# A change to a kernel

A Trainium2 kernel in raw Bass. Each change is traced through the code before it is run; then its result is given, and at the end why.

## The inputs

The reference program's inputs, by name, type and shape:

~~~text
L0_attn_x: float32 [1, 2048, 128]
L0_attn_Wq: float32 [128, 128]
L0_attn_bq: float32 [128]
L0_attn_Wk: float32 [128, 128]
L0_attn_bk: float32 [128]
L0_attn_Wv: float32 [128, 128]
L0_attn_bv: float32 [128]
L0_attn_q_conv: float32 [128, 4]
L0_attn_k_conv: float32 [128, 4]
L0_attn_v_conv: float32 [128, 4]
L0_attn_Wa: float32 [128, 16]
L0_attn_ba: float32 [16]
L0_attn_Wb: float32 [128, 16]
L0_attn_bb: float32 [16]
L0_attn_Wg: float32 [128, 128]
L0_attn_bg: float32 [128]
L0_attn_gn_scale: float32 [128]
L0_attn_gn_bias: float32 [128]
L0_attn_Wo: float32 [128, 128]
L0_attn_bo: float32 [128]
L0_ffn_Wr1: float32 [128, 64]
L0_ffn_br1: float32 [64]
L0_ffn_ln_scale: float32 [64]
L0_ffn_ln_bias: float32 [64]
L0_ffn_Wr2: float32 [64, 8]
L0_ffn_br2: float32 [8]
L0_ffn_W1: float32 [8, 128, 1024]
L0_ffn_b1: float32 [8, 1024]
L0_ffn_W2: float32 [8, 512, 128]
L0_ffn_b2: float32 [8, 128]
L1_attn_ln1_scale: float32 [128]
L1_attn_ln1_bias: float32 [128]
L1_attn_Wq: float32 [128, 16, 8]
L1_attn_bq: float32 [16, 8]
L1_attn_Wk: float32 [128, 16, 8]
L1_attn_bk: float32 [16, 8]
L1_attn_Wv: float32 [128, 16, 8]
L1_attn_bv: float32 [16, 8]
L1_attn_Wo: float32 [16, 8, 128]
L1_attn_bo: float32 [128]
L1_attn_ln2_scale: float32 [128]
L1_attn_ln2_bias: float32 [128]
L1_attn_W1: float32 [128, 512]
L1_attn_b1: float32 [512]
L1_attn_W2: float32 [512, 128]
L1_attn_b2: float32 [128]
L1_ffn_Win: float32 [128, 64]
L1_ffn_bin_: float32 [64]
L1_ffn_W1: float32 [64, 16]
L1_ffn_b1: float32 [64, 16]
L1_ffn_W2: float32 [64, 16]
L1_ffn_b2: float32 [64]
L1_ffn_Wout: float32 [64, 128]
L1_ffn_bout: float32 [128]
L2_attn_wq: float32 [128, 128]
L2_attn_wk: float32 [128, 128]
L2_attn_wv: float32 [128, 128]
L2_attn_wgq: float32 [128, 64]
L2_attn_wgk: float32 [128, 64]
L2_attn_wgv: float32 [128, 64]
L2_attn_r_out_w: float32 [64, 128]
L2_attn_gate_local_w: float32 [16, 8]
L2_attn_gate_remote_w: float32 [16, 8]
L2_attn_w_out: float32 [128, 128]
L2_ffn_W_r: float32 [128, 128]
L2_ffn_W_k: float32 [128, 128]
L2_ffn_W_v: float32 [128, 128]
L2_ffn_mu_r: float32 [128]
L2_ffn_mu_k: float32 [128]
L3_attn_Wq: float32 [128, 1024]
L3_attn_Wkv: float32 [128, 2048]
L3_attn_Wo: float32 [1024, 128]
L3_attn_bo: float32 [128]
L3_ffn_attn_nw: float32 [128]
L3_ffn_attn_nb: float32 [128]
L3_ffn_wg: float32 [128, 8]
L3_ffn_inter_w: float32 [8, 128, 512]
L3_ffn_inter_b: float32 [8, 512]
L3_ffn_output_w: float32 [8, 512, 128]
L3_ffn_output_b: float32 [8, 128]
L3_ffn_res_inter_w: float32 [128, 512]
L3_ffn_res_inter_b: float32 [512]
L3_ffn_res_output_w: float32 [512, 128]
L3_ffn_res_output_b: float32 [128]
L3_ffn_res_coef: float32 [128, 2]
~~~

## The kernel

This version passes the check below. Parts that the changes do not touch are left out, as marked.

~~~python
import math
from contextlib import ExitStack, contextmanager
import concourse.bass as bass
from concourse import mybir
F32 = mybir.dt.float32
ALU = mybir.AluOpType
ACT = mybir.ActivationFunctionType
AX = mybir.AxisListType
ds = bass.ds
P = 128
TOK = 2048
CH = 512
NCH = TOK // CH
NT = TOK // P
HEADS, HD = 16, 8
LN_EPS = 1e-5
class Named:
    pass
def sbuf(nc, name, shape):
    return nc.sbuf_tensor(f"{name}_{nc.next_id()}", shape, F32)
def psum(nc, name, shape):
    return nc.psum_tensor(f"{name}_{nc.next_id()}", shape, F32)
def cs(c):
    return slice(c * CH, (c + 1) * CH)
@contextmanager
def stage(nc, *signals):
    sems = [nc.alloc_semaphore(f"{name}_{nc.next_id()}") for name in signals]
    with nc.Block() as block:
        yield (block, *sems)
    nc.clear_and_free_semaphores(sems)
    nc.all_engine_barrier()
# ... lines 32 to 45 left out
    for name, rows in VECTORS.items():
# ... lines 47 to 51 left out
def constants(nc, m, inp, alloc, x_dram):
    at, tiles = row_of_vectors()
    m.at = at
    m.ident = alloc("ident", [P, P])
# ... lines 56 to 61 left out
    m.ones = alloc("ones", [P, P])
    m.cols = alloc("cols", [P, tiles * P])
    m.col = lambda name, i=0, n=P: m.cols[0:n, at[name] + i:at[name] + i + 1]
    with ExitStack() as own:
        rows = own.enter_context(sbuf(nc, "vector_rows", [P, tiles, P]))
        turned = own.enter_context(psum(nc, "vectors_turned", [P, tiles, CH]))
        with stage(nc, "rows_zeroed", "ones_set", "shaped", "rows_loaded", "vectors_turned", "cols_ready",
# ... lines 69 to 71 left out
            def _(pool):
# ... lines 73 to 84 left out
                pool.affine_select(out=blocks, in_=blocks, compare_op=ALU.is_ge, fill=0.0, base=0,
                                   pattern=[[-HD, HEADS], [0, HD]], channel_multiplier=1).then_inc(shaped, 1)
                pool.wait_ge(shaped, 3)
                pool.affine_select(out=blocks, in_=blocks, compare_op=ALU.is_ge, fill=0.0, base=HD - 1,
                                   pattern=[[HD, HEADS], [0, HD]], channel_multiplier=-1).then_inc(shaped, 1)
                pool.affine_select(out=m.hdiv[:], in_=m.hdiv[:], compare_op=ALU.is_ge, fill=0.0, base=0,
                                   pattern=[[-32, 4]], channel_multiplier=1).then_inc(shaped, 1)
                pool.wait_ge(shaped, 5)
                pool.affine_select(out=m.hdiv[:], in_=m.hdiv[:], compare_op=ALU.is_ge, fill=0.0, base=31,
                                   pattern=[[32, 4]], channel_multiplier=-1).then_inc(shaped, 1)
            def load(eng, names):
                for name in names:
                    tile, r = divmod(at[name], P)
                    src = inp[name]
                    if len(src.shape) == 2:
                        src = src.rearrange("a b -> (a b)")
# ... lines 101 to 104 left out
            def _(sp):
                sp.dma_start(m.xn[:].rearrange("p (n f) -> p n f", f=P), x_dram.rearrange("b (n p) f -> p (b n) f", p=P)).then_inc(x_loaded, 16)
                sp.wait_ge(rows_zeroed, 1)
                load(sp, list(VECTORS)[0::2])
                sp.wait_ge(x_loaded, 16)
            @block.scalar
            def _(act):
                act.wait_ge(rows_zeroed, 1)
                load(act, list(VECTORS)[1::2])
            @block.vector
            def _(dve):
                dve.memset(rows[:], 0.0).then_inc(rows_zeroed, 1)
                for t in range(tiles):
                    dve.wait_ge(vectors_turned, t + 1)
                    dve.tensor_copy(m.cols[:, t * P:(t + 1) * P], turned[:, t, 0:P]).then_inc(cols_ready, 1)
                dve.wait_ge(shaped, 6)
                dve.tensor_reduce(m.hmod[:], m.head_ones[:].rearrange("p (g i d) -> p i g d", g=4, i=4)[:, :, :, 0],
                                  AX.X, ALU.max).then_inc(cols_ready, 1)
                dve.tensor_reduce(m.eye8[:], m.ident[:].rearrange("p (h e) -> p e h", e=HD),
                                  AX.X, ALU.max).then_inc(cols_ready, 1)
            @block.tensor
            def _(pe):
                pe.wait_ge(shaped, 6)
                pe.wait_ge(rows_loaded, 16 * len(VECTORS))
                for t in range(tiles):
                    pe.transpose(turned[:, t, 0:P], rows[:, t, :], m.ident[:]).then_inc(vectors_turned, 1)
def turn_in(nc, m):
    with ExitStack() as own:
        ps = own.enter_context(psum(nc, "x_turned", [P, NCH, CH]))
        with stage(nc, "x_turned", "xT_ready") as (block, x_turned, xT_ready):
            @block.tensor
            def _(pe):
                for n in range(NT):
                    c, k = divmod(n, CH // P)
                    pe.transpose(ps[:, c, k * P:(k + 1) * P], m.xn[:, n * P:(n + 1) * P], m.ident[:]).then_inc(x_turned, 1)
            @block.vector
            def _(dve):
# ... lines 142 to 148 stand in the diff
        with stage(nc, "y_turned", "y_copied", "y_stored") as (block, y_turned, y_copied, y_stored):
            @block.tensor
            def _(pe):
                for n in range(NT):
                    c, k = divmod(n, CH // P)
# ... lines 154 to 168 stand in the diff
    w = slice(0, width)
    with ExitStack() as own:
        mean = own.enter_context(psum(nc, "ln_mean", [P, NCH, CH]))
        var = own.enter_context(psum(nc, "ln_var", [P, NCH, CH]))
        cen = own.enter_context(sbuf(nc, "ln_centered", [P, TOK]))
        work = own.enter_context(sbuf(nc, "ln_work", [P, TOK]))
        epst = own.enter_context(sbuf(nc, "ln_eps", [P, 1]))
        with stage(nc, "eps_set", "mean_ready", "centered", "squared", "var_ready", "logged", "inverted", "normed",
                   "scaled", "activated", "loaded") as (
                block, eps_set, mean_ready, centered, squared, var_ready, logged, inverted, normed, scaled, activated,
                loaded):
            @block.sync
            def _(sp):
                for tile, source in loads:
                    sp.dma_start(tile, source).then_inc(loaded, 16)
                if loads:
                    sp.wait_ge(loaded, 16 * len(loads))
            @block.tensor
            def _(pe):
                for c in range(NCH):
                    pe.matmul(mean[w, c, :], m.mean_w[w, w], src[w, cs(c)], start=True, stop=True).then_inc(mean_ready, 1)
                for c in range(NCH):
                    pe.wait_ge(squared, c + 1)
                    pe.matmul(var[w, c, :], m.mean_w[w, w], work[w, cs(c)], start=True, stop=True).then_inc(var_ready, 1)
# ... lines 193 to 226 left out
        def _(sp):
            for dst, src in loads[0::2]:
                sp.dma_start(dst, src).then_inc(loaded, 16)
            sp.wait_ge(loaded, 16 * len(loads))
        @block.scalar
        def _(act):
            for dst, src in loads[1::2]:
                act.dma_start(dst, src).then_inc(loaded, 16)
# ... lines 235 to 237 left out
    sb = lambda name, shape: own.enter_context(sbuf(nc, name, shape))
# ... lines 239 to 248 left out
def l0_project(nc, m, r, w):
    with ExitStack() as own:
        sb = lambda name, shape: own.enter_context(sbuf(nc, name, shape))
# ... lines 252 to 255 left out
        ps = own.enter_context(psum(nc, "proj", [P, 2, 4, CH]))
        tmp = sb("tmp", [P, TOK])
        sq = sb("sq", [P, 2, TOK])
        norm_eps = sb("norm_eps", [P, 1])
        QKV = ((r.q, "L0_attn_bq"), (r.k, "L0_attn_bk"), (r.bv, "L0_attn_bv"))
# ... lines 261 to 370 left out
def l0_join(nc, m, r):
    GJ = 8
    NG = NSEG // GJ
    with ExitStack() as own:
        sb = lambda name, shape: own.enter_context(sbuf(nc, name, shape))
# ... lines 376 to 378 left out
        add = own.enter_context(psum(nc, "o_carried", [P, NCH, CH]))
        Zj = r.Z[:].rearrange("p k (e j) -> p k j e", e=HD)
        WIDE = [P, GJ, HEADS, HD]
        hb = m.head_ones[:].rearrange("p (h e) -> p h e", e=HD).unsqueeze(1).to_broadcast(WIDE)
        blocks = lambda x: x.rearrange("p j (h e) -> p j h e", e=HD)
        wide = lambda x: x.unsqueeze(2).to_broadcast(WIDE)
# ... lines 385 to 448 left out
        sb = lambda name, shape: own.enter_context(sbuf(nc, name, shape))
# ... lines 450 to 453 left out
        ps = own.enter_context(psum(nc, "group_sums", [P, CH]))
# ... lines 455 to 458 left out
            def _(act):
                act.activation(sq[:], r.o[:], ACT.Square, accum_out=st[:, 1:2]).then_inc(summed, 1)
                act.wait_ge(chain, 5)
                act.activation(st[:, 4:5], st[:, 4:5], ACT.Sqrt).then_inc(std_ready, 1)
            @block.tensor
            def _(pe):
                pe.wait_ge(summed, 2)
                pe.matmul(ps[:, 0:2], m.head_ones[:], st[:, 0:2], start=True, stop=True).then_inc(over_heads, 1)
                for c in range(NCH):
                    pe.wait_ge(gated, c + 1)
                    pe.matmul(po[:, c, :], wo[:], r.o[:, cs(c)], start=True, stop=True).then_inc(projected, 1)
# ... lines 470 to 472 left out
                def link(ins):
                    n[0] += 1
                    ins.then_inc(chain, 1)
                    dve.wait_ge(chain, n[0])
# ... lines 477 to 494 left out
EXPERTS = 8
FF = 512
FT = FF // P
def expert_weights(nc, m, h, width, w, bias, k, renormalize, wT, kept=None, post=None):
    SH = [P, NT, EXPERTS]
    SQ = [P, NT, EXPERTS, EXPERTS]
    with ExitStack() as own:
        sb = lambda name, shape: own.enter_context(sbuf(nc, name, shape))
        p, sel = sb("probs", SH), sb("selected", [P, 2, NT, EXPERTS])
# ... lines 504 to 507 left out
        logits = own.enter_context(psum(nc, "router_logits", [P, NT, EXPERTS]))
        turned = own.enter_context(psum(nc, "weights_turned", [P, NCH, CH]))
# ... lines 510 to 514 left out
            def _(pool):
                pool.memset(lower[:], 1.0).then_inc(lower_set, 1)
                pool.wait_ge(lower_set, 1)
                pool.affine_select(out=lower[:], in_=lower[:], compare_op=ALU.is_gt, fill=0.0, base=0,
                                   pattern=[[1, EXPERTS], [-1, EXPERTS]], channel_multiplier=0).then_inc(lower_shaped, 1)
# ... lines 520 to 538 left out
            def _(act):
                act.wait_ge(less_max, 1)
                act.activation(p[:], p[:], ACT.Exp).then_inc(exp_ready, 1)
# ... lines 542 to 544 left out
                def link(ins):
                    n[0] += 1
                    ins.then_inc(chain, 1)
                    dve.wait_ge(chain, n[0])
# ... lines 549 to 579 left out
def expert_sum(nc, m, src, w1, w2, halves, b1, b2, wT, scan=None):
    HT = halves * FT
    with ExitStack() as own:
        sb = lambda name, shape: own.enter_context(sbuf(nc, name, shape))
# ... lines 584 to 587 left out
        hid = sb("hidden", [P, 2, FT, CH])
# ... lines 589 to 591 left out
        ups = own.enter_context(psum(nc, "up", [P, 4, CH]))
        yps = own.enter_context(psum(nc, "down", [P, 2, CH]))
# ... lines 594 to 792 left out
def layer0_router(nc, m, inp, wT, loads):
    with ExitStack() as own:
        sb = lambda name, shape: own.enter_context(sbuf(nc, name, shape))
# ... lines 796 to 800 left out
        with psum(nc, "router_up", [R, NCH, CH]) as ps, stage(nc, "up", "biased") as (block, up, biased):
            @block.tensor
            def _(pe):
                for c in range(NCH):
                    pe.matmul(ps[:, c, :], wr1[:], m.xn[:, cs(c)], start=True, stop=True).then_inc(up, 1)
            @block.scalar
            def _(act):
                for c in range(NCH):
                    act.wait_ge(up, c + 1)
                    act.activation(h[:, cs(c)], ps[:, c, :], ACT.Identity, bias=m.col("L0_ffn_br1", 0, R)).then_inc(biased, 1)
        layernorm(nc, m, h, h, 1e-6, width=R, scale=m.col("L0_ffn_ln_scale", 0, R), bias=m.col("L0_ffn_ln_bias", 0, R),
                  after=ACT.Gelu_apprx_tanh, loads=loads)
        expert_weights(nc, m, h, R, wr2[:], br2[:], 2, True, wT)
def layer0(nc, m, inp):
    with ExitStack() as own:
        sb = lambda name, shape: own.enter_context(sbuf(nc, name, shape))
        r = Named()
        r.bv, r.a, r.nab, r.gate = (sb("r_" + name, [P, TOK]) for name in ("bv", "a", "nab", "gate"))
        r.Z, r.wo = sb("r_Z", [P, 2, HD * NSEG]), sb("r_wo", [P, 2, TOK])
        with ExitStack() as inner:
            sb = lambda name, shape: inner.enter_context(sbuf(nc, name, shape))
            wT = sb("weights_T", [EXPERTS, TOK])
            w, loads = l0_weights(nc, inner, inp)
            layer0_router(nc, m, inp, wT[:], loads)
            r.q, r.k = sb("r_q", [P, TOK]), sb("r_k", [P, TOK])
            l0_project(nc, m, r, w)
            scan = Named()
# ... lines 828 to 831 left out
            scan.Zk, scan.Zq, scan.aZ, scan.outer = (sb(n, [P, 2, HD * NSEG]) for n in ("Z_k", "Z_q", "a_Z", "u_k"))
            scan.u = sb("u", [P, 2, NSEG])
            scan.kq = sb("kq_spread", [P, 2, 2, HD, 2, NSEG])
            scan.ps = inner.enter_context(psum(nc, "kq_raw", [P, CH]))
            expert_sum(nc, m, m.xn, inp["L0_ffn_W1"], inp["L0_ffn_W2"], 2, "L0_ffn_b1", "L0_ffn_b2", wT, scan)
# ... lines 837 to 900 stand in the diff
                    for f in range(FT):
# ... lines 902 to 908 stand in the diff
        ups, yps = own.enter_context(psum(nc, "mlp_up", [P, 4, CH])), own.enter_context(psum(nc, "mlp_down", [P, 2, CH]))
        with stage(nc, "up", "hidden", "down", "based", "added") as (block, up, hidden, down, based, added):
            @block.tensor
            def _(pe):
                for c in range(NCH):
                    for f in range(FT):
                        if c:
                            pe.wait_ge(hidden, (c - 1) * FT + f + 1)
                        pe.matmul(ups[:, f, :], wa[:, f * P:(f + 1) * P], src[:, cs(c)], start=True, stop=True).then_inc(up, 1)
                    if c >= 2:
                        pe.wait_ge(added, c - 1)
                    for f in range(FT):
                        pe.wait_ge(hidden, c * FT + f + 1)
                        mm = pe.matmul(yps[:, c % 2, :], wb[:, f, :], hid[:, c % 2, f, :], start=(f == 0), stop=(f == FT - 1))
                    mm.then_inc(down, 1)
            @block.scalar
            def _(act):
                for c in range(NCH):
                    if c >= 2:
                        act.wait_ge(down, c - 1)
                    for f in range(FT):
                        act.wait_ge(up, c * FT + f + 1)
                        act.activation(hid[:, c % 2, f, :], ups[:, f, :], ACT.Gelu_apprx_tanh, bias=m.col(b1, f))\
                           .then_inc(hidden, 1)
            @block.gpsimd
            def _(pool):
                for c in range(NCH):
                    pool.tensor_tensor(m.x[:, cs(c)], m.x[:, cs(c)], base[:, cs(c)], ALU.add).then_inc(based, 1)
            @block.vector
            def _(dve):
                for c in range(NCH):
                    dve.wait_ge(down, c + 1)
                    dve.wait_ge(based, c + 1)
                    dve.scalar_tensor_tensor(out=m.x[:, cs(c)], in0=yps[:, c % 2, :], scalar=m.col(b2),
                                             in1=m.x[:, cs(c)], op0=ALU.add, op1=ALU.add).then_inc(added, 1)
def layer1_attention(nc, m, inp):
    KEPS = 1e-3
    with ExitStack() as own:
        sb = lambda name, shape: own.enter_context(sbuf(nc, name, shape))
        y, q, xres = sb("l1_y", [P, TOK]), sb("phi_q", [P, TOK]), sb("x_res", [P, TOK])
        wq, wkv, wo, bkv = sb("w_q", [P, P]), sb("w_kv", [P, 2 * P]), sb("w_o", [P, P]), sb("b_kv", [1, 2 * P])
        loads = [(wq[:], inp["L1_attn_Wq"].rearrange("i h d -> i (h d)")),
# ... lines 951 to 990 left out
                def _(act):
                    for c in range(NCH):
                        act.wait_ge(q_logits, c + 1)
                        act.activation(q[:, cs(c)], qps[:, c, :], ACT.Relu, bias=m.col("L1_attn_bq")).then_inc(q_biased, 1)
# ... lines 995 to 1063 left out
def layer1_ffn(nc, m, inp):
    U, INNER = 64, 16
    UT = U * INNER // P
    PER = P // INNER
    with ExitStack() as own:
        sb = lambda name, shape: own.enter_context(sbuf(nc, name, shape))
# ... lines 1070 to 1072 left out
        s, hid, g = sb("units", [U, TOK]), sb("unit_hidden", [P, 2, CH]), sb("unit_out", [U, TOK])
# ... lines 1074 to 1124 left out
            def _(act):
                for k in range(NCH * UT):
                    c, i = divmod(k, UT)
                    act.wait_ge(spread, k + 1)
                    if k >= 2:
                        act.wait_ge(summed, k - 1)
                    act.activation(hid[:, k % 2, :], hps[:, k % 2, :], ACT.Relu, bias=m.col("L1_ffn_b1", i),
                                   scale=m.col("L1_ffn_W1", i)).then_inc(hidden, 1)
# ... lines 1133 to 1151 left out
        sb = lambda name, shape: own.enter_context(sbuf(nc, name, shape))
# ... lines 1153 to 1159 left out
        ps = own.enter_context(psum(nc, "rk", [P, 4, CH]))
# ... lines 1161 to 1193 left out
            def _(pool):
                pool.memset(prev[:, 0:1], 0.0).then_inc(zeroed, 1)
                pool.tensor_copy(prev[:, 1:TOK], m.xn[:, 0:TOK - 1]).then_inc(prev_ready, 1)
                for c in range(NCH):
                    pool.wait_ge(gated, c + 1)
                    pool.tensor_tensor(m.x[:, cs(c)], m.x[:, cs(c)], rr[:, cs(c)], ALU.add).then_inc(added, 1)
# ... lines 1200 to 1221 left out
def l2_window(nc, m, inp, r):
    STEPS = TOK // (2 * WIN)
    KW = 2 * WIN
    with ExitStack() as own:
        sb = lambda name, shape: own.enter_context(sbuf(nc, name, shape))
# ... lines 1227 to 1242 left out
        tps = own.enter_context(psum(nc, "window_turned", [P, 2, CH]))
# ... lines 1244 to 1427 left out
def l2_latent(nc, m, inp, r):
    NL = LAT
    W = LH * NL
    LD = 64
    with ExitStack() as own:
        sb = lambda name, shape: own.enter_context(sbuf(nc, name, shape))
        wg = sb("w_latent", [P, 3, LD])
# ... lines 1435 to 1444 left out
        cps = own.enter_context(psum(nc, "latent_const", [P, CH]))
        qps = own.enter_context(psum(nc, "latent_q_raw", [P, CH]))
        sps = own.enter_context(psum(nc, "latent_qk", [P, 2, CH]))
        tps = own.enter_context(psum(nc, "latent_turned", [P, 2, CH]))
# ... lines 1449 to 1601 left out
def layer2_attention(nc, m, inp):
    with ExitStack() as own:
        sb = lambda name, shape: own.enter_context(sbuf(nc, name, shape))
# ... lines 1605 to 1616 left out
                def _(pe):
                    for c in range(NCH):
                        pe.matmul(ps[:, 0, c, :], w[:, 0, :], m.xn[:, cs(c)], start=True, stop=True).then_inc(q_raw, 1)
                        pe.matmul(ps[:, 1, c, :], w[:, 1, :], m.xn[:, cs(c)], start=True, stop=True).then_inc(k_raw, 1)
                @block.scalar
                def _(act):
                    for c in range(NCH):
                        act.wait_ge(q_raw, c + 1)
                        act.activation(r.q[:, cs(c)], ps[:, 0, c, :], ACT.Copy).then_inc(q_ready, 1)
                @block.vector
                def _(dve):
                    for i, name in enumerate(("L2_attn_gate_local_w", "L2_attn_gate_remote_w")):
                        dve.tensor_scalar(gate_w[:, i, :], m.head_ones[:], m.col(name), None, ALU.mult).then_inc(gates, 1)
                    for c in range(NCH):
                        dve.wait_ge(k_raw, c + 1)
                        dve.tensor_copy(r.k[:, cs(c)], ps[:, 1, c, :]).then_inc(k_ready, 1)
# ... lines 1633 to 1638 left out
        with stage(nc, "logits", "gated", "rem_raw", "local_scaled", "rem_scaled", "mixed", "projected", "added") as (
# ... lines 1640 to 1658 left out
            def _(act):
                for c in range(NCH):
                    if c >= 2:
                        act.wait_ge(mixed, c - 1)
                    for i in range(2):
                        act.wait_ge(logits, 2 * c + i + 1)
                        act.activation(gate[:, i, c % 2, :], gps[:, i, c % 2, :], ACT.Sigmoid).then_inc(gated, 1)
# ... lines 1666 to 1683 left out
def weave(a, b, early=0.0):
    out, i = [], 0
    for j, y in enumerate(b):
        while i < len(a) and i * len(b) <= (j + early) * len(a):
            out.append(a[i])
# ... lines 1689 to 1695 stand in the diff
    VW = 2 * DH + 1
    PAIRS = NT // 2
    LAG = 2
    ORDER = [NT - 1 - p // 2 if p % 2 == 0 else p // 2 for p in range(NT)]
    BLOCKS = NT + 1
    hi = slice(DH, P)
    UNITS = [("k", 0), ("k", 1), ("k", 2), ("k", 3), ("q", 0), ("q", 3), ("q", 1), ("q", 2)]
# ... lines 1703 to 1705 left out
    RING = 3
    slots, slot_of = [None], {}
    for p in range(2, NT + 2):
        for half in (1, 0):
            slot_of[p, half] = len(slots)
            slots.append((p, half))
    assert len(slots) % RING == 0
    for p in range(2):
        for half in (1, 0):
            slot_of[p, half] = slot_of[NT + p, half] - len(slots)
# ... lines 1716 to 1748 left out
    with ExitStack() as own:
        sb = lambda name, shape, dt=F32: own.enter_context(nc.sbuf_tensor(f"{name}_{nc.next_id()}", shape, dt))
        o_all = sb("o_all", [P, H // 2, NT, 2, DH])
        with ExitStack() as inner:
# ... lines 1753 to 1767 left out
            with stage(nc, "wv_loaded", "w_loaded0", "w_loaded1", "const_set", "q_raw", "k_raw", "v_raw", "q_high", "q_low", "k_highs",
# ... lines 1769 to 1822 left out
                def _(pool):
                    def finish(at, par, pair, piece):
# ... lines 1825 to 1831 left out
                        pool.tensor_tensor(o_all[:, ds(pair, 1), n, par, :], part(0).unsqueeze(1),
                                           den[:, par, 1, n].unsqueeze(1).unsqueeze(3).to_broadcast([P, 1, NT // 2, DH]), ALU.mult)\
# ... lines 1834 to 1838 left out
                        pool.tensor_tensor(diag, diag, tri[:], ALU.mult).then_inc(masked, 1)
                    def low(at, p):
                        buf, b0, n = place(p)
                        wait(pool, p_high, at(NT, p + 1))
                        turned_before(pool, low_turned, at, p)
# ... lines 1844 to 1849 stand in the diff
                        pool.affine_select(out=tri[:], in_=tri[:], compare_op=ALU.is_ge, fill=0.0, base=0,
                                           pattern=[[-1, P]], channel_multiplier=1).then_inc(const_set, 1)
                        pool.wait_ge(const_set, 3)
                    def head(at, par, i, first, last):
                        for p in range(NT):
# ... lines 1855 to 1866 left out
                def _(pe):
                    def free(at, p, half, first):
                        slot, ahead = slot_of[p, half] - RING, 0
                        if slot < 0:
                            slot, ahead = slot + len(slots), -1
                        if slots[slot] is None:
                            slot -= RING
                            if slot < 0:
                                slot, ahead = slot + len(slots), ahead - 1
# ... lines 1876 to 1882 left out
                    def unit_free(at, u):
                        kind = UNITS[u - 1][0]
                        wait(pe, q_low if kind == "q" else k_lows, at(NCH, unit_count((u - 1) % PAIRS), 1 if u else 0))
                    def project(at, par, u, b):
                        kind, c = UNITS[u]
# ... lines 1888 to 2070 left out
        tps = own.enter_context(psum(nc, "o_turned", [P, 2, CH]))
# ... lines 2072 to 2074 left out
        with stage(nc, "turned", "copied", "projected", "added") as (block, turned, copied, projected, added):
            @block.tensor
            def _(pe):
# ... lines 2078 to 2081 left out
                for i in range(NCH * KT):
# ... lines 2083 to 2085 left out
                    for n in range(4):
                        mm = pe.transpose(tps[:, i % 2, n * P:(n + 1) * P], o_all[:, k, ORDER.index(4 * c + n), :, :].rearrange("p r d -> p (r d)"), m.ident[:])
                    mm.then_inc(turned, 1)
# ... lines 2089 to 2092 left out
            def _(act):
                for i in range(NCH * KT):
                    act.wait_ge(turned, i + 1)
                    if i >= 2:
                        act.wait_ge(projected, i - 1)
                    act.activation(oT[:, i % 2, :], tps[:, i % 2, :], ACT.Copy).then_inc(copied, 1)
            @block.vector
            def _(dve):
                for c in range(NCH):
                    dve.wait_ge(projected, (c + 1) * KT)
                    dve.scalar_tensor_tensor(out=m.x[:, cs(c)], in0=ops[:, c, :], scalar=m.col("L3_attn_bo"),
                                             in1=m.x[:, cs(c)], op0=ALU.add, op1=ALU.add).then_inc(added, 1)
def build(nc, inp, out):
    with ExitStack() as own:
        m = Named()
        alloc = lambda name, shape: own.enter_context(sbuf(nc, name, shape))
        m.x = alloc("x_features", [P, TOK])
# ... lines 2110 to 2121 stand in the diff
    import concourse.bacc as _bacc
    from concourse import mybir as _mybir
    from concourse.bass_utils import run_bass_kernel_spmd as _run
    nc = _bacc.Bacc("TRN2", target_bir_lowering=False, num_devices=1)
    arrays, args = {}, {}
    for name in inputs:
        a = _np.ascontiguousarray(inputs[name])
        arrays[f"in_{name}_dram"] = a
        args[name] = nc.dram_tensor(f"in_{name}_dram", a.shape, _mybir.dt.from_np(a.dtype), kind="ExternalInput").ap()
    shape, dtype = _OUTS[0]
    out = nc.dram_tensor("out_0_dram", shape, _mybir.dt.from_np(_np.dtype(dtype)), kind="ExternalOutput").ap()
# ... lines 2133 to 2135 left out
~~~

## The check

Each version is built for the chip and then run in the instruction-level simulator with its race detector on. The run must end, and the outputs must be finite and agree with the reference within bounds. A version can fail by a data race, a semaphore race, a deadlock, NaN or inf, wrong values, a read of memory that it has not written, or a refusal by the build. The simulator fills memory that was never written with NaN and refuses most reads of bytes that still belong to an earlier tile.

## Change 1, to the kernel above

~~~diff
--- before.py
+++ after.py
@@ -142,7 +142,7 @@
                 for c in range(NCH):
                     dve.wait_ge(x_turned, (c + 1) * (CH // P))
                     dve.tensor_copy(m.x[:, cs(c)], ps[:, c, :]).then_inc(xT_ready, 1)
-def turn_out(nc, m, out_dram):
+def turn_out(nc, m, out_dram, r):
     with ExitStack() as own:
         xtm = own.enter_context(sbuf(nc, "y_token_major", [P, NT, P]))
         ps = own.enter_context(psum(nc, "y_turned", [P, NCH, CH]))
@@ -154,15 +154,17 @@
                     pe.transpose(ps[:, c, k * P:(k + 1) * P], m.x[:, n * P:(n + 1) * P], m.ident[:]).then_inc(y_turned, 1)
             @block.vector
             def _(dve):
-                for c in range(NCH):
+                dve.wait_ge(r.gathered, 16 * NT)
+                for n in range(NT):
+                    c, k = divmod(n, CH // P)
                     dve.wait_ge(y_turned, (c + 1) * (CH // P))
-                    dve.tensor_copy(xtm[:, 4 * c:4 * c + 4, :], ps[:, c, :].rearrange("p (n f) -> p n f", f=P))\
-                       .then_inc(y_copied, 1)
+                    dve.scalar_tensor_tensor(out=xtm[:, n, :], in0=r.moe[:, n, :], scalar=r.weight[:, n:n + 1],
+                                             in1=ps[:, c, k * P:(k + 1) * P], op0=ALU.mult, op1=ALU.add).then_inc(y_copied, 1)
             @block.sync
             def _(sp):
                 out = out_dram.rearrange("b (n p) f -> p (b n) f", p=P)
                 for c in range(NCH):
-                    sp.wait_ge(y_copied, c + 1)
+                    sp.wait_ge(y_copied, 4 * c + 4)
                     sp.dma_start(out[:, 4 * c:4 * c + 4, :], xtm[:, 4 * c:4 * c + 4, :]).then_inc(y_stored, 16)
                 sp.wait_ge(y_stored, 16 * NCH)
 def layernorm(nc, m, src, dst, eps, width=P, scale=None, bias=None, after=None, loads=()):
@@ -837,64 +839,125 @@
         r.o = own.enter_context(sbuf(nc, "r_o", [P, TOK]))
         l0_join(nc, m, r)
         l0_output(nc, m, inp, r)
-def layer3_experts(nc, m, inp):
-    CAP = max(4, TOK // EXPERTS)
+CAP = max(4, TOK // EXPERTS)
+ST = CAP // P
+SLOTS = EXPERTS * CAP
+DROPPED = float(2 * SLOTS)
+def layer3_moe(nc, m, inp, r):
     with ExitStack() as own:
         sb = lambda name, shape: own.enter_context(sbuf(nc, name, shape))
-        wg, coef_w = sb("w_gate", [P, EXPERTS]), sb("w_coef", [P, 2])
+        w1, w2 = sb("w_up3", [P, EXPERTS, FF]), sb("w_down3", [P, EXPERTS, FT, P])
+        b2 = sb("b_down3", [P, EXPERTS, P])
+        disp = nc.dram_tensor(f"dispatched_{nc.next_id()}", [SLOTS, P], F32, kind="Internal").ap()
+        r.expert_rows = nc.dram_tensor(f"expert_rows_{nc.next_id()}", [SLOTS, P], F32, kind="Internal").ap()
+        loaded, zeroed, scattered = (nc.alloc_semaphore(f"{n}_{nc.next_id()}") for n in ("experts_loaded", "disp_zeroed", "scattered"))
+        moe_route(nc, m, inp, r, disp, w1, w2, b2, loaded, zeroed, scattered)
+        moe_experts(nc, m, r, disp, w1, w2, b2, loaded, scattered)
+        nc.clear_and_free_semaphores([loaded, zeroed, scattered])
+        nc.all_engine_barrier()
+def moe_route(nc, m, inp, r, disp, w1x, w2x, b2x, loaded, zeroed, scattered):
+    SH = [P, NT, EXPERTS]
+    with ExitStack() as own:
+        sb = lambda name, shape: own.enter_context(sbuf(nc, name, shape))
+        wgc = sb("w_gate_coef", [P, EXPERTS + 2])
         w1, w2 = sb("w_res_up", [P, FF]), sb("w_res_down", [P, FT, P])
-        y, wT = sb("attn_out", [P, TOK]), sb("weights_T3", [EXPERTS, TOK])
+        y = sb("attn_out", [P, TOK])
         dif = sb("coef_dif", [P, 2, P])
-        cf = sb("coef", [P, 2, TOK])
+        cf = sb("coef", [P, TOK])
         hid = sb("res_hidden", [P, 2, FT, CH])
+        late, rank, base = sb("later_tokens", [P, P]), sb("rank", [P, EXPERTS]), sb("slot_base", [P, EXPERTS])
+        e = sb("exps", [P, NT, EXPERTS + 2])
+        sel, tmp = sb("selected", SH), sb("tmp_e", SH)
+        pre = sb("counts", [P, 5, NT, EXPERTS])
+        t = sb("per_token", [P, 9, NT])
+        rows = sb("y_rows", [P, NT, P])
         layernorm(nc, m, m.xn, y, 1e-12, scale=m.col("L3_ffn_attn_nw"), bias=m.col("L3_ffn_attn_nb"),
-                  loads=[(wg[:], inp["L3_ffn_wg"]), (coef_w[:], inp["L3_ffn_res_coef"]), (w1[:], inp["L3_ffn_res_inter_w"]),
+                  loads=[(wgc[:, 0:EXPERTS], inp["L3_ffn_wg"]), (wgc[:, EXPERTS:], inp["L3_ffn_res_coef"]),
+                         (w1[:], inp["L3_ffn_res_inter_w"]),
                          (w2[:], inp["L3_ffn_res_output_w"].rearrange("(t p) n -> p t n", p=P))])
-        expert_weights(nc, m, y, P, wg[:], None, 1, False, wT[:], kept=CAP)
-        with psum(nc, "coef_logits", [P, 2, CH]) as cps, psum(nc, "res_up", [P, 4, CH]) as ups, \
+        with psum(nc, "router_pos", [P, CH]) as lp, psum(nc, "res_up", [P, 4, CH]) as ups, \
                 psum(nc, "res_down", [P, 2, CH]) as yps, \
-                stage(nc, "dif_ready", "logits", "coef_ready", "wT_done", "up", "hidden", "down", "res_weighted", "summed") as (
-                block, dif_ready, logits, coef_ready, wT_done, up, hidden, down, res_weighted, summed):
-            @block.vector
-            def _(dve):
-                dve.tensor_scalar(dif[:, 0, 0:1], coef_w[:, 0:1], coef_w[:, 1:2], None, ALU.subtract).then_inc(dif_ready, 1)
-                dve.wait_ge(dif_ready, 1)
-                dve.tensor_copy(dif[:, 1, :], dif[:, 0, 0:1].to_broadcast([P, P])).then_inc(dif_ready, 1)
-                for c in range(NCH):
-                    dve.wait_ge(coef_ready, 2 * c + 2)
-                    dve.tensor_tensor(wT[:, cs(c)], wT[:, cs(c)], cf[0:EXPERTS, 1, cs(c)], ALU.mult).then_inc(wT_done, 1)
-                    dve.tensor_tensor(m.x[:, cs(c)], m.x[:, cs(c)], m.xn[:, cs(c)], ALU.add).then_inc(summed, 1)
-                for c in range(NCH):
-                    dve.wait_ge(down, c + 1)
-                    dve.scalar_tensor_tensor(out=cf[:, 0, cs(c)], in0=yps[:, c % 2, :], scalar=m.col("L3_ffn_res_output_b"),
-                                             in1=cf[:, 0, cs(c)], op0=ALU.add, op1=ALU.mult).then_inc(res_weighted, 1)
-                    dve.wait_ge(res_weighted, c + 1)
-                    dve.wait_ge(summed, NCH)
-                    dve.tensor_tensor(m.x[:, cs(c)], m.x[:, cs(c)], cf[:, 0, cs(c)], ALU.add).then_inc(summed, 1)
+                stage(nc, "const_set", "late_ready", "logits_ready", "less_max", "exp_ready", "chain", "selected", "counted",
+                      "pos_ready", "slots_ready", "y_turned", "rows_ready", "dif_ready", "coef_logits", "coef_ready",
+                      "up", "hidden", "down", "res_weighted", "summed") as (
+                block, const_set, late_ready, logits_ready, less_max, exp_ready, chain, selected, counted,
+                pos_ready, slots_ready, y_turned, rows_ready, dif_ready, coef_logits, coef_ready,
+                up, hidden, down, res_weighted, summed):
+            logits = lp[:, 0:NT * (EXPERTS + 2)].rearrange("p (n e) -> p n e", e=EXPERTS + 2)
+            pos = lp[:, 2 * P:2 * P + NT * EXPERTS]
+            @block.sync
+            def _(sp):
+                sp.dma_start(w1x[:], inp["L3_ffn_inter_w"].rearrange("e p f -> p e f")).then_inc(loaded, 16)
+                sp.wait_ge(const_set, 1)
+                sp.dma_start(disp.rearrange("(n p) f -> p n f", p=P), r.moe[:]).then_inc(zeroed, 16)
+                sp.dma_start(w2x[:], inp["L3_ffn_output_w"].rearrange("e (t p) n -> p e t n", p=P)).then_inc(loaded, 16)
+                sp.dma_start(b2x[:], inp["L3_ffn_output_b"].partition_broadcast(P)).then_inc(loaded, 16)
+            @block.gpsimd
+            def _(pool):
+                pool.memset(r.moe[:], 0.0).then_inc(const_set, 1)
+                pool.iota(rank[:], pattern=[[-1, EXPERTS]], base=EXPERTS, channel_multiplier=0,
+                          allow_small_or_imprecise_dtypes=True).then_inc(const_set, 1)
+                pool.iota(base[:], pattern=[[CAP, EXPERTS]], base=-1, channel_multiplier=0,
+                          allow_small_or_imprecise_dtypes=True).then_inc(const_set, 1)
+                pool.memset(late[:], -1.0).then_inc(const_set, 1)
+                pool.wait_ge(const_set, 4)
+                pool.affine_select(out=late[:], in_=late[:], compare_op=ALU.is_gt, fill=0.0, base=0,
+                                   pattern=[[-1, P]], channel_multiplier=1).then_inc(late_ready, 1)
+                pool.wait_ge(zeroed, 16)
+                pool.wait_ge(rows_ready, NCH)
+                pool.wait_ge(slots_ready, 1)
+                for n in range(NT):
+                    pool.indirect_dma_start(out=disp, out_offset=bass.IndirectOffsetOnAxis(ap=r.slot[:, n:n + 1], axis=0),
+                                            in_=rows[:, n, :], in_offset=None, bounds_check=SLOTS - 1, oob_is_err=False)\
+                        .then_inc(scattered, 16)
+                pool.wait_ge(scattered, 16 * NT)
             @block.tensor
             def _(pe):
+                for n in range(NT):
+                    mm = pe.matmul(logits[:, n, :], y[:, n * P:(n + 1) * P], wgc[:], start=True, stop=True)
+                mm.then_inc(logits_ready, 1)
                 pe.wait_ge(dif_ready, 2)
                 for c in range(NCH):
                     if c >= 2:
-                        pe.wait_ge(coef_ready, 2 * (c - 1))
-                    pe.matmul(cps[:, c % 2, :], dif[:, 1, :], y[:, cs(c)], start=True, stop=True).then_inc(logits, 1)
+                        pe.wait_ge(coef_ready, c - 1)
+                    pe.matmul(yps[:, c % 2, :], dif[:, 1, :], y[:, cs(c)], start=True, stop=True).then_inc(coef_logits, 1)
+                    for k in range(4):
+                        n = 4 * c + k
+                        mm = pe.transpose(ups[:, c, k * P:(k + 1) * P], y[:, n * P:(n + 1) * P], m.ident[:])
+                    mm.then_inc(y_turned, 1)
+                def positions():
+                    pe.wait_ge(selected, 1)
+                    pe.wait_ge(late_ready, 1)
+                    pe.matmul(pos, late[:], sel[:].rearrange("p n e -> p (n e)"), start=True, stop=False)
+                    pe.wait_ge(counted, 1)
+                    pe.matmul(pos, m.ones[:], pre[:, 4].rearrange("p n e -> p (n e)"), start=False, stop=True).then_inc(pos_ready, 1)
                 for c in range(NCH):
                     for f in range(FT):
                         if c:
                             pe.wait_ge(hidden, (c - 1) * FT + f + 1)
+                        else:
+                            pe.wait_ge(rows_ready, f + 1)
                         pe.matmul(ups[:, f, :], w1[:, f * P:(f + 1) * P], y[:, cs(c)], start=True, stop=True).then_inc(up, 1)
+                    if c == 0:
+                        positions()
                     if c >= 2:
                         pe.wait_ge(res_weighted, c - 1)
+                    else:
+                        pe.wait_ge(coef_ready, NCH)
                     for f in range(FT):
                         pe.wait_ge(hidden, c * FT + f + 1)
                         mm = pe.matmul(yps[:, c % 2, :], w2[:, f, :], hid[:, c % 2, f, :], start=(f == 0), stop=(f == FT - 1))
                     mm.then_inc(down, 1)
             @block.scalar
             def _(act):
-                for c in range(NCH):
-                    act.wait_ge(logits, c + 1)
-                    act.activation(cf[:, 0, cs(c)], cps[:, c % 2, :], ACT.Sigmoid).then_inc(coef_ready, 1)
-                    act.activation(cf[:, 1, cs(c)], cps[:, c % 2, :], ACT.Sigmoid, scale=-1.0).then_inc(coef_ready, 1)
+                act.wait_ge(less_max, 2)
+                act.activation(e[:], e[:], ACT.Exp).then_inc(exp_ready, 1)
+                for c in range(NCH):
+                    act.wait_ge(y_turned, c + 1)
+                    act.activation(rows[:, 4 * c:4 * c + 4, :].rearrange("p n f -> p (n f)"), ups[:, c, :], ACT.Copy)\
+                        .then_inc(rows_ready, 1)
+                    act.wait_ge(coef_logits, c + 1)
+                    act.activation(cf[:, cs(c)], yps[:, c % 2, :], ACT.Sigmoid).then_inc(coef_ready, 1)
                 for c in range(NCH):
                     if c >= 2:
                         act.wait_ge(down, c - 1)
@@ -902,7 +965,142 @@
                         act.wait_ge(up, c * FT + f + 1)
                         act.activation(hid[:, c % 2, f, :], ups[:, f, :], ACT.Gelu_apprx_tanh,
                                        bias=m.col("L3_ffn_res_inter_b", f)).then_inc(hidden, 1)
-        expert_sum(nc, m, y, inp["L3_ffn_inter_w"], inp["L3_ffn_output_w"], 1, "L3_ffn_inter_b", "L3_ffn_output_b", wT)
+            @block.vector
+            def _(dve):
+                n = [0]
+                def link(ins):
+                    n[0] += 1
+                    ins.then_inc(chain, 1)
+                    dve.wait_ge(chain, n[0])
+                wide = lambda x: x.unsqueeze(2).to_broadcast(SH)
+                dve.tensor_scalar(dif[:, 0, 0:1], wgc[:, EXPERTS:EXPERTS + 1], wgc[:, EXPERTS + 1:], None, ALU.subtract)\
+                   .then_inc(dif_ready, 1)
+                dve.wait_ge(dif_ready, 1)
+                dve.tensor_copy(dif[:, 1, :], dif[:, 0, 0:1].to_broadcast([P, P])).then_inc(dif_ready, 1)
+                dve.wait_ge(logits_ready, 1)
+                link(dve.tensor_reduce(t[:, 0, :], logits[:, :, 0:EXPERTS], AX.X, ALU.max))
+                dve.tensor_tensor(e[:, :, 0:EXPERTS], logits[:, :, 0:EXPERTS], wide(t[:, 0, :]), ALU.subtract).then_inc(less_max, 1)
+                link(dve.tensor_reduce(t[:, 1, :], logits[:, :, EXPERTS:], AX.X, ALU.max))
+                dve.tensor_tensor(e[:, :, EXPERTS:], logits[:, :, EXPERTS:], t[:, 1, :].unsqueeze(2).to_broadcast([P, NT, 2]),
+                                  ALU.subtract).then_inc(less_max, 1)
+                dve.wait_ge(exp_ready, 1)
+                dve.wait_ge(const_set, 4)
+                link(dve.scalar_tensor_tensor(out=tmp[:], in0=e[:, :, 0:EXPERTS], scalar=1.0,
+                                              in1=rank[:].unsqueeze(1).to_broadcast(SH), op0=ALU.is_ge, op1=ALU.mult))
+                link(dve.tensor_reduce(t[:, 2, :], tmp[:], AX.X, ALU.max))
+                link(dve.tensor_tensor(sel[:], rank[:].unsqueeze(1).to_broadcast(SH), wide(t[:, 2, :]), ALU.is_equal))
+                dve.tensor_copy(pre[:, 0], sel[:]).then_inc(selected, 1)
+                dve.wait_ge(selected, 1)
+                for k in range(4):
+                    d = 1 << k
+                    dve.tensor_copy(pre[:, k + 1, 0:d], pre[:, k, 0:d]).then_inc(chain, 1)
+                    n[0] += 1
+                    link(dve.tensor_tensor(pre[:, k + 1, d:], pre[:, k, d:], pre[:, k, 0:NT - d], ALU.add))
+                dve.tensor_copy(t[:, 0, 0:1], pre[:, 4, 0, 0:1]).then_inc(counted, 1)
+                link(dve.tensor_tensor(tmp[:], sel[:], base[:].unsqueeze(1).to_broadcast(SH), ALU.mult))
+                link(dve.tensor_reduce(t[:, 3, :], tmp[:], AX.X, ALU.add))
+                link(dve.tensor_reduce(t[:, 4, :], e[:, :, 0:EXPERTS], AX.X, ALU.add))
+                link(dve.tensor_reduce(t[:, 5, :], e[:, :, EXPERTS:], AX.X, ALU.add))
+                link(dve.tensor_tensor(t[:, 4, :], t[:, 4, :], t[:, 5, :], ALU.mult))
+                link(dve.reciprocal(t[:, 5, :], t[:, 4, :]))
+                link(dve.tensor_tensor(t[:, 5, :], t[:, 5, :], e[:, :, EXPERTS + 1], ALU.mult))
+                dve.wait_ge(pos_ready, 1)
+                link(dve.tensor_tensor(tmp[:], pos.rearrange("p (n e) -> p n e", e=EXPERTS), sel[:], ALU.mult))
+                link(dve.tensor_reduce(t[:, 6, :], tmp[:], AX.X, ALU.add))
+                link(dve.tensor_scalar(t[:, 7, :], t[:, 6, :], float(CAP), DROPPED, ALU.is_gt, ALU.mult))
+                link(dve.tensor_tensor(t[:, 3, :], t[:, 3, :], t[:, 6, :], ALU.add))
+                dve.tensor_tensor(r.slot[:], t[:, 3, :], t[:, 7, :], ALU.add).then_inc(slots_ready, 1)
+                link(dve.tensor_scalar(t[:, 8, :], t[:, 6, :], float(CAP), None, ALU.is_le))
+                dve.tensor_tensor(r.weight[:], t[:, 8, :], t[:, 5, :], ALU.mult).then_inc(slots_ready, 1)
+                for c in range(NCH):
+                    dve.tensor_tensor(m.x[:, cs(c)], m.x[:, cs(c)], m.xn[:, cs(c)], ALU.add).then_inc(summed, 1)
+                for c in range(NCH):
+                    dve.wait_ge(coef_ready, c + 1)
+                    dve.wait_ge(down, c + 1)
+                    dve.scalar_tensor_tensor(out=cf[:, cs(c)], in0=yps[:, c % 2, :], scalar=m.col("L3_ffn_res_output_b"),
+                                             in1=cf[:, cs(c)], op0=ALU.add, op1=ALU.mult).then_inc(res_weighted, 1)
+                    dve.wait_ge(res_weighted, c + 1)
+                    dve.wait_ge(summed, NCH)
+                    dve.tensor_tensor(m.x[:, cs(c)], m.x[:, cs(c)], cf[:, cs(c)], ALU.add).then_inc(summed, 1)
+def moe_experts(nc, m, r, disp, w1, w2, b2, loaded, scattered):
+    with ExitStack() as own:
+        sb = lambda name, shape: own.enter_context(sbuf(nc, name, shape))
+        slots = sb("slot_rows", [P, NT, P])
+        xs = sb("slot_features", [P, SLOTS])
+        hid = sb("expert_hidden", [P, 2, FT, CAP])
+        out = sb("expert_out", [P, EXPERTS, ST, P])
+        tps = own.enter_context(psum(nc, "slots_turned", [P, 2, CH]))
+        ups = own.enter_context(psum(nc, "expert_up", [P, 2, FT, CAP]))
+        dps = own.enter_context(psum(nc, "expert_down", [P, 2, CH]))
+        with stage(nc, "rows0", "rows1", "rows2", "rows3", "turned", "features", "up", "hidden", "down", "biased") as (
+                block, rows0, rows1, rows2, rows3, turned, features, up, hidden, down, biased):
+            rows = (rows0, rows1, rows2, rows3)
+            @block.sync
+            def _(sp):
+                sp.wait_ge(scattered, 16 * NT)
+                src = disp.rearrange("(n p) f -> p n f", p=P)
+                for c in range(NCH):
+                    sp.dma_start(slots[:, 4 * c:4 * c + 4, :], src[:, 4 * c:4 * c + 4, :]).then_inc(rows[c], 16)
+                dst = r.expert_rows.rearrange("(e s p) f -> p e s f", s=ST, p=P)
+                for e in range(EXPERTS):
+                    sp.wait_ge(biased, e + 1)
+                    sp.dma_start(dst[:, e, :, :], out[:, e, :, :]).then_inc(r.stored, 16)
+                sp.wait_ge(r.stored, 16 * EXPERTS)
+            @block.tensor
+            def _(pe):
+                def turn(c):
+                    pe.wait_ge(rows[c], 16)
+                    if c >= 2:
+                        pe.wait_ge(features, c - 1)
+                    for k in range(4):
+                        mm = pe.transpose(tps[:, c % 2, k * P:(k + 1) * P], slots[:, 4 * c + k, :], m.ident[:])
+                    mm.then_inc(turned, 1)
+                def down_of(e):
+                    if e >= 2:
+                        pe.wait_ge(biased, e - 1)
+                    for s in range(ST):
+                        for f in range(FT):
+                            pe.wait_ge(hidden, e * FT + f + 1)
+                            mm = pe.matmul(dps[:, e % 2, s * P:(s + 1) * P], hid[:, e % 2, f, s * P:(s + 1) * P], w2[:, e, f, :],
+                                           start=(f == 0), stop=(f == FT - 1))
+                    mm.then_inc(down, 1)
+                turn(0)
+                pe.wait_ge(loaded, 48)
+                for e in range(EXPERTS):
+                    if e % 2 == 0 and e // 2 + 1 < NCH:
+                        turn(e // 2 + 1)
+                    pe.wait_ge(features, e // 2 + 1)
+                    for f in range(FT):
+                        if e >= 2:
+                            pe.wait_ge(hidden, (e - 2) * FT + f // 2 * 2 + 2)
+                        pe.matmul(ups[:, e % 2, f, :], w1[:, e, f * P:(f + 1) * P], xs[:, e * CAP:(e + 1) * CAP],
+                                  start=True, stop=True).then_inc(up, 1)
+                    if e:
+                        down_of(e - 1)
+                down_of(EXPERTS - 1)
+            @block.scalar
+            def _(act):
+                for e in range(EXPERTS):
+                    if e >= 2:
+                        act.wait_ge(down, e - 1)
+                    for f in range(FT):
+                        act.wait_ge(up, e * FT + f // 2 * 2 + 2)
+                        act.activation(hid[:, e % 2, f, :], ups[:, e % 2, f, :], ACT.Gelu_apprx_tanh,
+                                       bias=m.col("L3_ffn_inter_b", e * FT + f)).then_inc(hidden, 1)
+            @block.vector
+            def _(dve):
+                dve.wait_ge(loaded, 48)
+                for c in range(NCH):
+                    dve.wait_ge(turned, c + 1)
+                    dve.tensor_copy(xs[:, cs(c)], tps[:, c % 2, :]).then_inc(features, 1)
+                    for e in (2 * c - 1, 2 * c):
+                        if e >= 0:
+                            bias_out(dve, e, down, biased, dps, b2, out)
+                bias_out(dve, EXPERTS - 1, down, biased, dps, b2, out)
+def bias_out(dve, e, down, biased, dps, b2, out):
+    dve.wait_ge(down, e + 1)
+    dve.tensor_tensor(out[:, e, :, :], dps[:, e % 2, 0:CAP].rearrange("p (s f) -> p s f", f=P),
+                      b2[:, e, :].unsqueeze(1).to_broadcast([P, ST, P]), ALU.add).then_inc(biased, 1)
 def hidden_mlp(nc, m, src, wa, wb, b1, b2, base):
     with ExitStack() as own:
         hid = own.enter_context(sbuf(nc, "mlp_hidden", [P, 2, FT, CH]))
@@ -1689,7 +1887,7 @@
             i += 1
         out.append(y)
     return out + a[i:]
-def layer3_attention(nc, m, inp):
+def layer3_attention(nc, m, inp, r):
     H, DH = 16, 64
     SCALE, EPS = DH ** -0.5, 1e-8
     LIFT = 2.0 ** 14
@@ -1844,6 +2042,11 @@
                         pool.tensor_tensor(flat(pl[:, buf, b0:b0 + n, :]), flat(p32[:, buf, b0:b0 + n, :]),
                                            flat(ph[:, buf, b0:b0 + n, :]), ALU.subtract).then_inc(p_low, 1)
                     def prologue(at):
+                        pool.wait_ge(r.stored, 16 * EXPERTS)
+                        for n in range(NT):
+                            pool.indirect_dma_start(out=r.moe[:, n, :], out_offset=None, in_=r.expert_rows,
+                                                    in_offset=bass.IndirectOffsetOnAxis(ap=r.slot[:, n:n + 1], axis=0),
+                                                    bounds_check=SLOTS - 1, oob_is_err=False).then_inc(r.gathered, 16)
                         pool.memset(tri[:], 1.0).then_inc(const_set, 1)
                         pool.memset(v2[:, :, :, 2 * DH:VW + 1], 1.0).then_inc(const_set, 1)
                         pool.wait_ge(const_set, 2)
@@ -2110,12 +2313,19 @@
         m.xn = alloc("xn_features", [P, TOK])
         constants(nc, m, inp, alloc, inp["L0_attn_x"])
         turn_in(nc, m)
-        for branches in ((layer0,), (layer1_attention, layer1_ffn), (layer2_attention, layer2_ffn),
-                         (layer3_attention, layer3_experts)):
+        for branches in ((layer0,), (layer1_attention, layer1_ffn), (layer2_attention, layer2_ffn)):
             layernorm(nc, m, m.x, m.xn, LN_EPS)
             for branch in branches:
                 branch(nc, m, inp)
-        turn_out(nc, m, out)
+        r = Named()
+        r.moe, r.weight = alloc("moe_rows", [P, NT, P]), alloc("moe_weight", [P, NT])
+        r.slot = own.enter_context(nc.sbuf_tensor(f"slot_{nc.next_id()}", [P, NT], mybir.dt.uint32))
+        r.stored, r.gathered = (nc.alloc_semaphore(f"{n}_{nc.next_id()}") for n in ("experts_stored", "moe_gathered"))
+        layernorm(nc, m, m.x, m.xn, LN_EPS)
+        layer3_moe(nc, m, inp, r)
+        layer3_attention(nc, m, inp, r)
+        turn_out(nc, m, out, r)
+        nc.clear_and_free_semaphores([r.stored, r.gathered])
 _OUTS = [((1, 2048, 128), 'float32')]
 def kernel(**inputs):
     import numpy as _np
~~~

### Trace

1. Hunks, in order.
- `turn_out` takes `r`, waits `r.gathered` 256, and does 16 `scalar_tensor_tensor` ops; `y_copied` now reaches 16 and SP waits `4 * c + 4`.
- `layer3_experts` becomes `layer3_moe`: two DRAM tensors [2048, 128], semaphores `loaded`, `zeroed`, `scattered`, and stages `moe_route` and `moe_experts`.
- `moe_route`: PSUM `lp` 1 bank, `ups` 4, `yps` 2.
- `moe_experts`: `tps` 2, `ups` 4, `dps` 2.
- `layer3_attention` takes `r`; its Pool `prologue` gathers 16 tiles.
- `build` allocates `r.moe` (8192 B), `r.weight`, `r.slot` and two semaphores, and runs MoE before attention.

2. PSUM space. Route holds 1+4+2 = 7 banks. In experts, `[P, 2, FT, CAP]` is 2·4·256·4 = 8192 B, 4 banks, so 2+4+2 = 8. Both fit, and `layernorm` has released its 8 before route opens its own.

3. SBUF for the MoE. Weights are 16+16+4 KiB. Route adds about 50 KiB, the layernorm scratch 16, and the long-lived tiles about 31. That is far below 208 KiB. Attention gains about 8.1 KiB of persistent tiles beside `o_all` at 64 KiB; its other tiles are left out, so no total can be formed.

4. Does the slot arithmetic hold? `late` keeps -1 where p - i > 0, so `late.T @ sel` is minus the count of later tokens in the tile. `pre[:, 4]` after d = 1, 2, 4, 8 is the inclusive prefix over 16 tiles, and `m.ones` sums it over partitions. So `pos` is a 1-based rank. Slot = 256e - 1 + pos, in 0..2047 for kept tokens and unique. For pos > 256, 4096 is added, beyond `bounds_check=SLOTS - 1`. All are whole numbers far below 2^24, so the uint32 output is exact.

5. Selection: the row maximum gives exp(0), and the ScalarE pages of the Trainium skill give ±0 its own special result, which for exp should be 1, so `is_ge 1.0` holds. `rank` is 8..1, and its max picks the first tie. Weight = 1/(sumE·sumC)·e[9]: the top gate 1/sumE times e[9]/sumC, the softmax second coefficient, equal to the old `Sigmoid` with `scale=-1.0`. It is multiplied by `is_le CAP`. Values agree with the old form.

6. Bank `lp`: the logits use columns 0..159, `pos` 256..383. Can the `start=True` of `pos` meet a DVE read of logits? PE waits `selected` 1. DVE reaches that after `exp_ready`, which follows `less_max` 2, incremented by the last logits reads. Ordered. The second `pos` matmul has no other matmul into `lp` between it and the first, so the bits survive, as the skill's PSUM page requires.

7. Does `counted` cover `pre[:, 4]`? In the loop each copy increments `chain`, `n[0]` rises, and `link` waits for both. The copy carrying `counted` comes after that wait. Closed. `selected` likewise follows the link on `sel`.

8. Reuse of `ups` and `yps` in route. Transposes fill bank c and ACT copies it out with `rows_ready`; the first up matmul f waits `rows_ready, f + 1`. Coefficients: c=2 waits `coef_ready` 1 and c=3 waits 2, freeing `yps` 0 and 1. Down c=0 waits `coef_ready` 4; c=2 and c=3 wait `res_weighted` 1 and 2. No bank is open to two engines.

9. Does route hang? ACT needs `less_max` 2; DVE needs `logits_ready`, first on PE. PE then does its four transpose chunks, up c=0, and `positions`, which needs DVE (already fed by ACT) and Pool `late_ready`. DVE waits `pos_ready`, then `down` 1, which PE issues before waiting `res_weighted` 1 at c=2. ACT waits `down` 1 only at c=2. It drains.

10. DRAM `disp`. SP waits `const_set` 1, the first Pool memset, of `r.moe`. Could a later increment meet it? All four come from Pool, and a Pool instruction completes only when all eight cores are done; each core handles them in order, so the first completes first. Pool waits `zeroed` 16, `rows_ready` 4 and `slots_ready` 1 before scattering. The 16 scatters are mutually unordered, but step 4 makes their rows disjoint and repeats are out of bounds. The skill's rule that scatter indices be unique within one DMA is kept. How the detector treats indirect addresses is not shown.

11. `loaded`: three DMAs share it and the only waits are for 48, the full sum, so partial counts cannot mislead. They cross the stage boundary into tiles of `layer3_moe`, which outlive both stages. `rows` is released only after Pool's `scattered, 16 * NT`.

12. Experts, PE against DVE. PE: turn(0), turn(1), up 0, up 1, down 0, turn(2) (features 1), up 2 (features 2), down 1, up 3, down 2, turn(3) (features 2). DVE: copy 0, bias 0 (down 1), copy 1, bias 1, bias 2 (down 3, after up 3, needing only features 2), copy 2, bias 3, bias 4 (down 5, after up 5, features 3), copy 3, bias 5, 6, 7. At e=6, features 4 needs bias 4 done, and down 5 was issued at e=5. No cycle.

13. Expert banks. Slices f=0,1 share a bank. ACT waits `up, e * FT + f // 2 * 2 + 2`, so for e=0 f=0 it waits 2: both written. PE e=2 f=0 waits `hidden` 2: both read. f=2 waits 4. Good. `dps[:, e % 2]` holds s=0 then s=1; s=0 has finished accumulating when s=1 starts, and DVE reads after the last. PE e=2 waits `biased` 1; `hid` reuse waits `down` 1.

14. Layout: `out` rows go to `(e s p)`, slot = 256e + 128s + p, matching `xs` columns and `hid[..., s*P:...]`. Unused slots carry zero rows, so their results are finite and never gathered.

15. Gather: Pool waits `r.stored` 128, all eight stores. A dropped token leaves its `r.moe` row at the memset 0, times weight 0. `turn_out` waits 256, and its DVE op has one PSUM input. SP's waits 4, 8, 12, 16 match four copies per chunk. `prologue` has literal counts such as `pool.wait_ge(const_set, 3)`, consistent with running once; its call is left out.

16. Order swap: attention's last write is `ops + bo + m.x`, and route adds `m.xn` and the residual MLP. Both are sums into `m.x`, and route's layernorm reads `m.xn` and writes `y`. Reordering changes only rounding.

17. Weighing: no certain fault appears. What remains is attention's SBUF room and the handling of the indirect DMAs. The riskiest new access is the scatter into `disp` and its reload, closed by `pool.wait_ge(zeroed, 16)` and `sp.wait_ge(scattered, 16 * NT)`. The forecast is a pass.

Verdict before the run: it passes the check (chance of passing: 75 in 100).

### Result

The version passed the check. It also gave the right result on a Trainium2 chip.

## Why change 1 passed

A near version failed with a data race:

~~~text
PsumBankConflict: PSUM bank conflict (core 0): Activation READ(expert_up_8706) and the earlier PE WRITE(expert_up_8706) both use PSUM bank 2, partitions 0-31, and nothing orders them: the earlier instruction is PE instruction #1855 and engine Activation is only synchronized with PE instructions through #1854.
Prior Instruction I-8758 :  PE Matmult out=[dt.float32@expert_up_8706_set+256:[[2048, 128], [1, 256]]] in=[dt.float32@slot_features_8702_set:[[2048, 128], [1, 256]], dt.float32@w_up3_8179_set+128:[[4096, 128], [1, 128]]] start_tensor_calc=True stop_tensor_calc=True tile_size=(128, 128) tile_position=(0, 0)  update:S[up_8714]++1
[cut]
~~~

From that version to this one:

~~~diff
--- before.py
+++ after.py
@@ -158,5 +158,5 @@
                 for n in range(NT):
                     c, k = divmod(n, CH // P)
-                    dve.wait_ge(y_turned, n + 1)
+                    dve.wait_ge(y_turned, (c + 1) * (CH // P))
                     dve.scalar_tensor_tensor(out=xtm[:, n, :], in0=r.moe[:, n, :], scalar=r.weight[:, n:n + 1],
                                              in1=ps[:, c, k * P:(k + 1) * P], op0=ALU.mult, op1=ALU.add).then_inc(y_copied, 1)
@@ -1073,5 +1073,5 @@
                     for f in range(FT):
                         if e >= 2:
-                            pe.wait_ge(hidden, (e - 2) * FT + f + 1)
+                            pe.wait_ge(hidden, (e - 2) * FT + f // 2 * 2 + 2)
                         pe.matmul(ups[:, e % 2, f, :], w1[:, e, f * P:(f + 1) * P], xs[:, e * CAP:(e + 1) * CAP],
                                   start=True, stop=True).then_inc(up, 1)
@@ -1085,5 +1085,5 @@
                         act.wait_ge(down, e - 1)
                     for f in range(FT):
-                        act.wait_ge(up, e * FT + f + 1)
+                        act.wait_ge(up, e * FT + f // 2 * 2 + 2)
                         act.activation(hid[:, e % 2, f, :], ups[:, e % 2, f, :], ACT.Gelu_apprx_tanh,
                                        bias=m.col("L3_ffn_inter_b", e * FT + f)).then_inc(hidden, 1)
~~~

The easiest break was in `ups[:, e % 2, f, :]`. One slice is 256 fp32 = 1024 B, so f = 0 and 1 share a 2 KiB bank, and so do 2 and 3. ACT must not read f = 0 while PE still writes f = 1. `act.wait_ge(up, e * FT + f // 2 * 2 + 2)` asks for 2 at e = 0, f = 0 and for 4 at f = 2, so both writes to the bank are done.

In the other direction, `pe.wait_ge(hidden, (e - 2) * FT + f // 2 * 2 + 2)` makes PE at e = 2, f = 0 wait until both slices have been read.

The near version waited for `e * FT + f + 1`, which is 1 at f = 0. Its message shows just that: a PE write at `+256` (f = 1) of `expert_up`, with Activation synchronized only through #1854, one instruction before #1855. The read is likely f = 0 of expert 0. The Trainium skill's PSUM page states the rule: different engines must be kept apart by bank and quadrant, even on disjoint columns.

`turn_out` has the same shape: four transposes per bank, and now four DVE reads per bank. `dve.wait_ge(y_turned, (c + 1) * (CH // P))` keeps the old chunk count. The near version's `n + 1` there would likely conflict too; not run to that point.

The trace in hindsight. The forecast was right. Step 13 decided it: it saw that f = 0 and 1 share a bank and recounted the waits as 2, 2 and 4. Step 15 checked `turn_out` by its counts 256 and 4, 8, 12, 16 and by the single PSUM input of its DVE op, and left out that DVE reads a bank holding four transposes, which the `y_turned` wait covers. The pass settles the doubts of step 3 about attention's SBUF room and of step 10 about indirect addresses. The first rested on left-out tiles, the second on unseen detector behaviour. Step 15 also leaned on the left-out call of `prologue`.

To carry over. When a PSUM tile's slices become smaller than 2 KiB, or a whole-bank read is split into several, check that each consumer waits for every write in the bank that does not itself wait for that read, and each rewrite waits for every read of it, not just those of its own slice.
